# A change to a kernel

A Trainium2 kernel in raw Bass. Each change is traced through the code before it is run; then its result is given, and at the end why.

## The inputs

From the reference program:

~~~python
kernel_name = 'mk_xattn_ffn_d1_seqx_r2_40f416'
~~~

The reference program's inputs, by name, type and shape:

~~~text
x: float32 [4, 1024, 1024]
ctx_2048: float32 [4, 1024, 1024]
L0_xattn_gamma: float32 []
L0_ffn_U: float32 [8, 1024, 64]
L0_ffn_V: float32 [8, 64, 1024]
L0_ffn_W1: float32 [1024, 1024]
L0_ffn_b1: float32 [1024]
L0_ffn_W2: float32 [1024, 8]
L0_ffn_b2: float32 [8]
~~~

## The kernel

This version passes the check below. Parts that the changes do not touch are left out, as marked.

~~~python
from contextlib import ExitStack
import concourse.bass as bass
from concourse import mybir
F32 = mybir.dt.float32
F32R = mybir.dt.float32r
ALU = mybir.AluOpType
ACT = mybir.ActivationFunctionType
AX_X = mybir.AxisListType.X
P = 128
BANK = 512
FIRST = 4
EPS = 1e-5
class SbufMap:
    def __init__(self, nc, offset):
        self.nc, self.at = nc, offset
    def tensor(self, name, shape, dtype=F32):
        size = 4
        for n in shape[1:]:
            size *= n
        got = self.nc.alloc_sbuf_tensor_at(name, shape, dtype, offset=self.at)
        self.at += (size + 31) // 32 * 32
        assert self.at <= self.nc.sbuf_usable_end, name
        return got
def as_f32(tile):
    return tile.bitcast(F32)
def interleave(big, small, lead, rate):
# ... lines 27 to 29 left out
    while big or small:
        order += small[:rate]
        del small[:rate]
# ... lines 33 to 59 stand in the diff
    for b in range(4):
        under = SbufMap(nc, place.at)
# ... lines 62 to 64 left out
    q_hi, q_lo, k_hi, k_lo = ([place.tensor(f"{name}0", [P, L], F32R)] for name in ("q_hi", "q_lo", "k_hi", "k_lo"))
    for name, tiles in (("q_hi", q_hi), ("q_lo", q_lo), ("k_hi", k_hi), ("k_lo", k_lo)):
# ... lines 67 to 70 left out
    q32 = place.tensor("q32", [P, L])
    v_raw = place.tensor("v_raw", [P, JB, P])
    assert place.at == shared["nt_at"] + 8 * L * 4
# ... lines 74 to 83 stand in the diff
    first_rstd = [place.tensor(f"first_rstd{k}", [P, 1]) for k in range(FIRST)]
    first_neg_mean = [place.tensor(f"first_neg_mean{k}", [P, 1]) for k in range(FIRST)]
    first_shift = [place.tensor(f"first_shift{k}", [P, 1]) for k in range(FIRST)]
    gamma_col = place.tensor("gamma_col", [P, 1])
    stats = [place.tensor(f"stats{b}", [P, 12]) for b in range(2)]
    mean_var = [place.tensor(f"mean_var{b}", [P, 2]) for b in range(2)]
# ... lines 90 to 99 left out
    scores, attended = shared["scores"], shared["attended"]
# ... lines 101 to 107 stand in the diff
    s_negmean = sem("s_negmean")
    s_q32, s_qhi, s_qlo = sem("s_q32"), sem("s_qhi"), sem("s_qlo")
# ... lines 110 to 112 left out
    s_pthi, s_ptlo = sem("s_pthi"), sem("s_ptlo")
# ... lines 114 to 122 stand in the diff
    s_f_n = [sem(f"s_f_n{k}") for k in range(FIRST)]
    s_turn, s_hi, s_lo = shared["s_turn"], shared["s_hi"], shared["s_lo"]
    first_n = shared["first_n"]
# ... lines 126 to 128 left out
    def quarter_in(h, n, j, parity, lag):
        back = (j - lag) // JB
        at = (j - lag) % JB
        if isinstance(h, int) and h + back < 0 or isinstance(h, int) and h + back >= heads:
            return None
# ... lines 134 to 142 stand in the diff
        slot(heads - 1, (heads - 1) * JB, 1, False, True)
        return heads, heads * JB
    def sync(sp):
        def rows_of(h):
            return bass.ts(h, P)
        def load_x(h):
            sp.dma_start(x_raw[:], x[rows_of(h), :]).then_inc(s_x_in, 16)
        def load_k(h):
            sp.dma_start(k_raw[:], ctx[rows_of(h), :]).then_inc(s_k_in, 16)
# ... lines 152 to 154 left out
        def load_v_native(h, parity):
# ... lines 156 to 163 stand in the diff
            for pair in range(2):
# ... lines 165 to 168 left out
        def send_gain(h, half):
            sp.wait_ge(s_gain, h * 2 + half + 1)
            sp.dma_start(scratch[bass.ds(h * 2 + half, 1), :].rearrange("a (p j) -> (a p) j", p=P),
# ... lines 172 to 186 stand in the diff
            known = isinstance(h, int)
            if not first:
                gather(h - 1, n - JB, 1, 1 - parity)
# ... lines 190 to 205 stand in the diff
        load_v(0)
        for tile, dram in shared["loads"]:
            sp.dma_start(tile, dram).then_inc(s_pre, 16)
# ... lines 209 to 212 left out
        load_v_native(0, 0)
# ... lines 214 to 239 stand in the diff
            nc.gpsimd.tensor_tensor(q_scale[b][:], var_scaled[b][:], minus_half[:], ALU.pow).then_inc(s_qscale, 1)
            pool.wait_ge(s_negmean, h + 1)
            pool.wait_ge(s_qscale, h + 1)
            nc.gpsimd.tensor_tensor(q_shift[b][:], neg_mean[b][:], q_scale[b][:], ALU.mult).then_inc(s_qshift, 1)
        def low_keys(h, b):
            pool.wait_ge(s_khi, h + 1)
            nc.gpsimd.tensor_tensor(k_lo[b][:], k_raw[:], as_f32(k_hi[b][:]), ALU.subtract).then_inc(s_klo, 1)
# ... lines 247 to 255 stand in the diff
            count, half, q, _, parity = quarter
            keys = slice(*QUARTER_KEYS[q])
            pool.wait_ge(s_pthi, count + 1)
            nc.gpsimd.tensor_tensor(pt_lo[2 * parity + half][:, :, keys, :], pt[2 * parity + half][:, :, keys, :],
# ... lines 260 to 270 stand in the diff
            pool.wait_ge(s_f_rstd, k + 1)
# ... lines 272 to 290 stand in the diff
                    first_factor(0)
        nc.gpsimd.memset(minus_half[:], -0.5).then_inc(s_const, 1)
        nc.gpsimd.memset(shared["zero_col"][:], 0.0).then_inc(s_const, 1)
        nc.gpsimd.memset(ident[:], 0.0).then_inc(s_const, 1)
        pool.wait_ge(s_const, 3)
        nc.gpsimd.affine_select(out=ident[:], in_=ident[:], compare_op=ALU.not_equal, fill=1.0, base=0,
                                pattern=[[-1, P]], channel_multiplier=1).then_inc(s_const, 1)
# ... lines 298 to 300 left out
        for j in range(JB):
# ... lines 302 to 319 stand in the diff
        def high_probs(quarter):
            if quarter is None:
                return
            count, half, q, head, parity = quarter
# ... lines 324 to 329 left out
        def load_x(h):
            act.dma_start(x_raw[:], x[rows_of(h), :]).then_inc(s_x_in, 16)
        def load_k(h):
            act.dma_start(k_raw[:], ctx[rows_of(h), :]).then_inc(s_k_in, 16)
        def load_v(h):
            act.dma_start(v_raw[:, 0:SPLIT, :], ctx_t[rows_of(h), 0:SPLIT * P].rearrange("p (b d) -> p b d", d=P)
                         ).then_inc(s_v_in, 16)
# ... lines 337 to 345 stand in the diff
                act.wait_ge(s_blocks, s - 1)
            nc.scalar.activation(probs[j % 2][:], scores[j % 2][:], ACT.Exp, bias=neg_max[:, j:j + 1],
                                 accum_out=row_sum[b][:, j:j + 1]).then_inc(s_exp, 1)
        def queries(h, b):
            act.wait_ge(s_qshift, h + 1)
            if not (isinstance(h, int) and h == 0):
                act.wait_ge(s_qlo, h)
# ... lines 353 to 383 left out
        def slot(h, n, parity, first, last):
            known = isinstance(h, int)
            more = not (known and h + 2 >= heads)
            for j in range(JB):
# ... lines 388 to 403 left out
                if j == 5 and more:
                    act.wait_ge(s_q32, h + 2)
                    load_x(h + 2)
                if j == 5 and not first:
# ... lines 408 to 421 stand in the diff
                if last and j == 7:
# ... lines 423 to 427 left out
        def first_high(u):
            act.wait_ge(s_turn, u + 1)
            nc.scalar.activation(shared["nt_hi"][first_place(u)], first_turned[u % 2], ACT.Copy).then_inc(s_hi, 1)
        for j in range(4):
            high_probs(quarter_in(h, n, j, 0, HIGH_LAG))
            if j == 1:
                normalise_first(1)
# ... lines 435 to 446 stand in the diff
            if not (isinstance(s, int) and s < 2):
                pe.wait_ge(s_exp, s - 1)
            queries = slice(j * P, (j + 1) * P)
            for i, (q, k) in enumerate(((q_hi, k_hi), (q_hi, k_lo), (q_lo, k_hi))):
                if j == 0 and i == 0:
                    pe.wait_ge(s_qhi, h + 1)
# ... lines 453 to 457 left out
                for c in range(2):
                    last = mm(scores[j % 2][:, c * BANK:(c + 1) * BANK], q[b][:, queries],
                              k[b][:, c * BANK:(c + 1) * BANK], start=(i == 0), stop=(i == 2))
            last.then_inc(s_scores, 1)
        def attended_products(quarter):
# ... lines 463 to 465 left out
            at = 2 * b + half
            pe.wait_ge(s_ptlo, count + 1)
            if q == 0:
                if half == 0:
# ... lines 470 to 476 stand in the diff
                    v = v_lo if i == 2 else v_hi
                    moved = pt_lo[at][:, :, key, :] if i == 1 else hi[half][q][:, :, key - first_key, :]
# ... lines 479 to 496 left out
        pe.wait_ge(s_const, 4)
        h, n = over_heads(pe, slot)
        for j in range(JB):
            attended_products(quarter_in(h, n, j, 0, LAG))
# ... lines 501 to 515 stand in the diff
            nc.vector.tensor_reduce(neg_max[:, j:j + 1], scores[j % 2][:], AX_X, ALU.max,
# ... lines 517 to 523 left out
        def statistics(h, b, c):
            if c == 0:
                dve.wait_ge(s_x_in, h * 16 + 16)
            nc.vector.bn_stats(stats[b][:, 6 * c:6 * c + 6],
                               x_raw[:, c * BANK:(c + 1) * BANK]).then_inc(s_stat, 1)
        def variance(h, b):
            nc.vector.bn_aggr(mean_var[b][:], stats[b][:]).then_inc(s_stats, 1)
            dve.wait_ge(s_stats, h + 1)
            nc.vector.tensor_scalar(neg_mean[b][:], mean_var[b][:, 0:1], -1.0, None, ALU.mult).then_inc(s_negmean, 1)
            nc.vector.tensor_scalar(var_scaled[b][:], mean_var[b][:, 1:2], EPS, float(P),
                                    ALU.add, ALU.mult).then_inc(s_var, 1)
        def inverse_sums(h, half, b):
# ... lines 536 to 541 stand in the diff
                nc.vector.bn_stats(stats[k % 2][:, 6 * c:6 * c + 6],
                                   first_n[k][:, c * BANK:(c + 1) * BANK]).then_inc(s_f_stat, 1)
            dve.wait_ge(s_f_stat, 2 * k + 2)
            nc.vector.bn_aggr(first_mean_var[k][:], stats[k % 2][:]).then_inc(s_f_stats, 1)
            dve.wait_ge(s_f_stats, k + 1)
            nc.vector.tensor_scalar(first_neg_mean[k][:], first_mean_var[k][:, 0:1], -1.0, None,
                                    ALU.mult).then_inc(s_f_var, 1)
            nc.vector.tensor_scalar(first_var_eps[k][:], first_mean_var[k][:, 1:2], EPS, None,
                                    ALU.add).then_inc(s_f_var, 1)
        def low_first(u):
            dve.wait_ge(s_hi, u + 1)
            at = first_place(u)
# ... lines 554 to 560 stand in the diff
                    dve.wait_ge(s_stat, h * 2 + 4)
                if j == 0 and not first:
# ... lines 563 to 570 stand in the diff
                    inverse_sums(h, 0, parity)
                if j in (0, 1) and not last:
# ... lines 573 to 603 stand in the diff
    groups = tiles // GT
    KB = D // P
    E = shared["w2_raw"].shape[2]
# ... lines 607 to 612 left out
    w2_both = shared["w2_both"]
    w2_raw, b1_col, b2_row = shared["w2_raw"], shared["b1_col"], shared["b2_row"]
    place = SbufMap(nc, shared["end"])
    home = shared["first_n"]
# ... lines 617 to 622 left out
    low, after = SbufMap(nc, place.at), SbufMap(nc, place.at)
    hidden = [place.tensor(f"hidden{b}", [P, BANK]) for b in range(2)]
# ... lines 625 to 637 stand in the diff
    logit_part = place.tensor("logit_part", [P, GT, E])
    logits = place.tensor("logits", [P, GT, E])
# ... lines 640 to 645 left out
    assert place.at <= shared["top_at"]
    work, lt_ps, l_ps, y_ps = (shared[name] for name in ("work", "lt_ps", "l_ps", "y_ps"))
# ... lines 648 to 654 stand in the diff
    s_squares, s_nhi, s_nlo = sem("s_squares"), sem("s_nhi"), sem("s_nlo")
# ... lines 656 to 665 left out
    s_y, s_yadd = [sem(f"s_y{b}") for b in range(2)], sem("s_yadd")
# ... lines 667 to 674 left out
    def gathered(k):
# ... lines 676 to 684 stand in the diff
    v_ready = len(chunks)
    chunks += [(u_raw[:, k, :], u_hi[:, k, :], u_lo[:, k, :]) for k in range(RB)]
    def chunks_at(e):
        return range(2 * e + 1, min(2 * e + 3, len(chunks)))
    def weights_loaded(eng, n):
        if n == 0:
            eng.wait_ge(shared["s_w1_low"], 16 * len(shared["w1_low_loads"]))
        if n in shared["w1_high_firsts"]:
            eng.wait_ge(shared["s_w1_high"][shared["w1_high_firsts"].index(n)], 16)
        if n == KB:
            eng.wait_ge(shared["s_v_all"], 16 * len(shared["v_loads"]))
        if n == v_ready:
# ... lines 697 to 703 stand in the diff
                sp.wait_ge(s_out[b], g * 32 + (i // 4) * 16)
            sp.dma_start(result[b][:], x1[bass.ts(g * GT + i // 2, P), i % 2 * BANK:(i % 2 + 1) * BANK]
                         ).then_inc(s_res[b], 16)
# ... lines 707 to 718 left out
        def spread_alpha(g, r):
# ... lines 720 to 723 left out
            for e in range(2):
                sp.dma_start(alpha_wide[r % 2][64 * e:64 * e + 64, :],
                             alphas[bass.ds(g * E + (2 * r + e), 1), :].rearrange("a n -> (a n)")
# ... lines 727 to 746 stand in the diff
            for r in range(RB):
                spread_alpha(g, r)
            store(g, 0)
            for i in range(1, 5):
                if not last and i < 3:
                    gather(g, i + 1)
                store(g, i)
# ... lines 754 to 760 stand in the diff
            sp.wait_ge(s_out[b], groups * 32)
    def gpsimd(pool):
# ... lines 763 to 788 stand in the diff
                                 bias=b1_col[:, e:e + 1]).then_inc(s_relu, 1)
            act.wait_ge(s_relu, g * KB + (e + 1))
            nc.scalar.activation(ht_hi[e % 2][:], hidden[e % 2][:], ACT.Copy).then_inc(s_hhi, 1)
        def high_gated(g, r):
            act.wait_ge(s_gated, g * RB + (r + 1))
            nc.scalar.activation(gt_hi[:, r, :], gated[:, r, :], ACT.Copy).then_inc(s_ghi, 1)
        def high_n(g, k):
            if k == 0:
                act.wait_ge(s_v, g * RB + RB)
            act.wait_ge(s_n_in[k], g * GATHERS + GATHERS)
            nc.scalar.activation(tokens_of(nt_hi, k), gathered(k), ACT.Copy).then_inc(s_nhi, 1)
        def slot(g, first, last):
# ... lines 801 to 807 stand in the diff
            act.wait_ge(s_centred, g + 1)
            nc.scalar.activation(e_logits[:], centred[:], ACT.Exp).then_inc(s_exp, 1)
            act.wait_ge(s_at_turn, g + 1)
            nc.scalar.activation(alpha_t[:], lt_ps[0:GT * E, 0:P], ACT.Copy).then_inc(s_at, 1)
            for r in range(RB):
                high_gated(g, r)
# ... lines 814 to 823 stand in the diff
        def hidden_products(g, e):
            def product(k, i):
                if k == 0 and i == 0:
                    if e == 0 and isinstance(g, int) and g == 0:
                        pe.wait_ge(s_lo, LEAD)
# ... lines 829 to 919 left out
    def low_weights(n, dve):
        raw, hi, lo = chunks[n]
        dve.wait_ge(s_whi, n + 1)
        nc.vector.tensor_tensor(lo, raw, as_f32(hi), ALU.subtract).then_inc(s_wlo, 1)
    def vector_first(dve):
        dve.wait_ge(s_w2, 1)
        nc.vector.tensor_tensor(w2_both[:, :, E:2 * E], w2_raw[:], as_f32(w2_both[:, :, 0:E]),
                                ALU.subtract).then_inc(s_w2, 1)
# ... lines 928 to 943 stand in the diff
        def turn_squares(g, k, first):
# ... lines 945 to 980 left out
        def add_residual(g, i):
            dve.wait_ge(s_y[i % 2], g * GT + (i // 2 + 1))
            dve.wait_ge(s_res[i % 4], g * 32 + (i // 4 * 16 + 16))
            nc.vector.tensor_tensor(result[i % 4][:], y_ps[i % 2], result[i % 4][:],
                                    ALU.add).then_inc(s_yadd, 1)
        def slot(g, first, last):
            for e in range(KB):
# ... lines 988 to 990 left out
                if e in STATISTICS_AT and not last:
                    k = STATISTICS_AT.index(e)
                    statistics(g, k)
                    dve.wait_ge(s_stat, g * (2 * GT) + (2 * k + 2))
                if e in NORMALISED_AT and not last:
                    normalise(g, NORMALISED_AT.index(e))
                if e in SQUARES_AT and not last:
                    turn_squares(g, SQUARES_AT.index(e), first)
                low_hidden(g, e)
# ... lines 1000 to 1005 stand in the diff
# ... lines 1006 to 1009 left out
            for i in range(2 * GT):
                add_residual(g, i)
# ... lines 1012 to 1022 stand in the diff
    place = SbufMap(nc, (nc.sbuf_base + 31) // 32 * 32)
    shared = {
        "w2_raw": place.tensor("w2_raw", [P, KB, E]),
        "w2_both": place.tensor("w2_both", [P, KB, 2 * E], F32R),
        "b1_col": place.tensor("b1_col", [P, KB]),
        "b2_row": place.tensor("b2_row", [P, E]),
        "ident": place.tensor("ident", [P, P]),
# ... lines 1030 to 1045 left out
    shared["first_n"] = [place.tensor(f"first_n{k}", [P, D]) for k in range(FIRST)]
# ... lines 1047 to 1063 left out
    with ExitStack() as stack:
        def sem(name):
# ... lines 1066 to 1074 stand in the diff
        attended = shared["attended"] = [psum(f"attended{b}", [P, BANK]) for b in range(2)]
        halves = [slice(c * BANK, (c + 1) * BANK) for c in range(2)]
        shared["turned"] = [tile[:] for tile in spare]
        shared["spare"] = [tile[:].rearrange("p k n -> p (k n)") for tile in spare]
        shared["work"] = [scores[1][:, half] for half in halves]
# ... lines 1080 to 1110 stand in the diff
    from concourse.bass_utils import run_bass_kernel_spmd
    x = np.asarray(inputs["x"])
    ctx = np.asarray(inputs["ctx_2048"])
    B, S, D = x.shape
    heads = B * S // P
    U, V = np.asarray(inputs["L0_ffn_U"]), np.asarray(inputs["L0_ffn_V"])
    experts, _, rank = U.shape
    ctx_t = ctx.reshape(heads, P, 2, 2, D // P, P // 4).transpose(0, 5, 3, 2, 4, 1)
# ... lines 1119 to 1134 left out
    args = [nc.dram_tensor(name, a.shape, mybir.dt.from_np(a.dtype), kind="ExternalInput").ap()
            for name, a in arrays.items()]
    args.append(nc.dram_tensor("out", (B * S, D), F32, kind="ExternalOutput").ap())
# ... lines 1138 to 1140 left out
~~~

## The check

Each version is built for the chip and then run in the instruction-level simulator with its race detector on. The run must end, and the outputs must be finite and agree with the reference within bounds. A version can fail by a data race, a semaphore race, a deadlock, NaN or inf, wrong values, a read of memory that it has not written, or a refusal by the build. The simulator fills memory that was never written with NaN and refuses most reads of bytes that still belong to an earlier tile.

## Change 1, to the kernel above

~~~diff
--- before.py
+++ after.py
@@ -33,27 +33,26 @@
         order += big[:1]
         del big[:1]
     return order
-def attention(nc, sem, x, ctx, ctx_t, gamma, x1, scratch, shared):
+def attention(nc, sem, x, ctx, ctx_t, gamma, att, x1, scratch, shared):
     rows, L = x.shape
     heads = rows // P
     JB = L // P
     HALF = JB // 2
-    SPLIT = 5
+    SPLIT = 6
     NAT = JB - SPLIT
     QB = 4
     SB = P // QB
     LAG = 12
     LOW_LAG = 10
     HIGH_LAG = 9
-    QUARTER_KEYS = ((0, 1), (1, 2), (2, 3), (3, 5))
+    QUARTER_KEYS = ((0, 1), (1, 2), (2, 4), (4, 6))
     assert L == 2 * BANK and HALF * P == BANK
     place = SbufMap(nc, shared["loaded_at"])
     pb = [place.tensor(f"pb{b}", [P, QB * JB, HALF, SB]) for b in range(2)]
     hi = [[place.tensor(f"pt_hi{b}_{q}", [P, QB, hi_k - lo_k, P], F32R) for q, (lo_k, hi_k) in
            enumerate(QUARTER_KEYS)] for b in range(1)]
     top = SbufMap(nc, shared["top_at"])
-    x1_out = [top.tensor(f"x1_out{b}", [P, BANK]) for b in range(2)]
-    hi.append([(top if q < 2 else place).tensor(f"pt_hi1_{q}", [P, QB, hi_k - lo_k, P], F32R)
+    hi.append([(top if q < 3 else place).tensor(f"pt_hi1_{q}", [P, QB, hi_k - lo_k, P], F32R)
                for q, (lo_k, hi_k) in enumerate(QUARTER_KEYS)])
     assert place.at == shared["loaded_end"]
     pt, pt_lo = [], []
@@ -74,10 +73,10 @@
     v_hi = [place.tensor(f"v_hi{b}", [P, SPLIT, P], F32R) for b in range(2)]
     v_lo = [place.tensor(f"v_lo{b}", [P, SPLIT, P], F32R) for b in range(2)]
     v_nat = [place.tensor(f"v_nat{b}", [P, NAT, P]) for b in range(2)]
-    x_res = place.tensor("x_res", [P, L])
+    x_half = place.tensor("x_half", [P, BANK])
     probs = [place.tensor(f"probs{b}", [P, L]) for b in range(2)]
-    gain_row = [place.tensor(f"gain_row{b}", [P, BANK]) for b in range(2)]
-    scaled = [place.tensor(f"scaled{b}", [P, BANK]) for b in range(2)]
+    gain_row = place.tensor("gain_row", [P, BANK])
+    att_out = [place.tensor(f"att_out{b}", [P, BANK]) for b in range(2)]
     first_in_order = [place.tensor("first_in_order0", [P, L])] + shared["first_n"][:FIRST - 1]
     first_mean_var = [place.tensor(f"first_mean_var{k}", [P, 2]) for k in range(FIRST)]
     first_var_eps = [place.tensor(f"first_var_eps{k}", [P, 1]) for k in range(FIRST)]
@@ -101,7 +100,7 @@
     first_turned = shared["turned"]
     s_gamma = sem("s_gamma")
     s_x_in, s_k_in, s_v_in, s_vn_in = sem("s_x_in"), sem("s_k_in"), sem("s_v_in"), sem("s_vn_in")
-    s_res_in = [sem(f"s_res_in{b}") for b in range(2)]
+    s_res_in = sem("s_res_in")
     s_pre = shared["s_pre"]
     s_stat, s_stats, s_var, s_qscale, s_qshift = (sem("s_stat"), sem("s_stats"), sem("s_var"), sem("s_qscale"),
                                                   sem("s_qshift"))
@@ -114,9 +113,9 @@
     s_pv = shared["s_pv"]
     s_inv, s_gain = sem("s_inv"), sem("s_gain")
     s_gain_out = [sem(f"s_gain_out{b}") for b in range(2)]
-    s_gain_in = [sem(f"s_gain_in{b}") for b in range(2)]
-    s_scaled, s_added = sem("s_scaled"), shared["s_added"]
-    s_x1, s_const = shared["s_x1"], shared["s_const"]
+    s_gain_in, s_scaled, s_added = sem("s_gain_in"), sem("s_scaled"), sem("s_added")
+    s_att_out = shared["s_att_out"]
+    s_att, s_const = shared["s_att"], shared["s_const"]
     s_f_in = [sem(f"s_f_in{k}") for k in range(FIRST)]
     s_f_stat, s_f_stats, s_f_var, s_f_rstd = sem("s_f_stat"), sem("s_f_stats"), sem("s_f_var"), sem("s_f_rstd")
     s_f_shift = sem("s_f_shift")
@@ -134,9 +133,9 @@
         return n + (j - lag), at // 4, at % 4, h + back, (parity + back) % 2
     def over_heads(eng, slot):
         slot(0, 0, 0, True, False)
-        for h in range(1, 4):
+        for h in range(1, FIRST + 4):
             slot(h, h * JB, h % 2, False, False)
-        with eng.Fori(2, heads // 2 - 1) as pair:
+        with eng.Fori(FIRST // 2 + 2, heads // 2 - 1) as pair:
             slot(pair * 2, pair * (2 * JB), 0, False, False)
             slot(pair * 2 + 1, pair * (2 * JB) + JB, 1, False, False)
         slot(heads - 2, (heads - 2) * JB, 0, False, False)
@@ -156,8 +155,8 @@
             sp.dma_start(v_nat[parity][:], ctx_t[rows_of(h), SPLIT * P:].rearrange("p (b d) -> p b d", d=P)
                          ).then_inc(s_vn_in, 16)
         def load_residual(h, b):
-            half = slice(b * BANK, (b + 1) * BANK)
-            sp.dma_start(x_res[:, half], x[rows_of(h), half]).then_inc(s_res_in[b], 16)
+            sp.wait_ge(s_added, h * 2 + b)
+            sp.dma_start(x_half[:], x[rows_of(h), b * BANK:(b + 1) * BANK]).then_inc(s_res_in, 16)
         def gather(h, n, half, parity):
             sp.wait_ge(s_blocks, n + 4 * half + 4)
             dst = pt[2 * parity + half]
@@ -172,15 +171,21 @@
                           gain[half][:]).then_inc(s_gain_out[half], 16)
         def spread_gain(h, half):
             sp.wait_ge(s_gain_out[half], h * 16 + 16)
-            sp.dma_start(gain_row[half][:], scratch[bass.ds(h * 2 + half, 1), :].rearrange("a n -> (a n)")
-                          .partition_broadcast(P)).then_inc(s_gain_in[half], 16)
-        def store_x1(h, b):
-            sp.wait_ge(s_added, h * 2 + b + 1)
-            sp.dma_start(x1[rows_of(h), b * BANK:(b + 1) * BANK], x1_out[b][:]).then_inc(s_x1[b], 16)
+            sp.wait_ge(s_scaled, h * 2 + half)
+            sp.dma_start(gain_row[:], scratch[bass.ds(h * 2 + half, 1), :].rearrange("a n -> (a n)")
+                         .partition_broadcast(P)).then_inc(s_gain_in, 16)
+        def store_attended(h, b):
+            if isinstance(h, int) and h < FIRST:
+                sp.wait_ge(s_added, h * 2 + b + 1)
+                dst = x1
+            else:
+                sp.wait_ge(s_att_out, h * 2 + b + 1)
+                dst = att
+            sp.dma_start(dst[rows_of(h), b * BANK:(b + 1) * BANK], att_out[b][:]).then_inc(s_att[b], 16)
         def load_first(n):
             sp.wait_ge(s_scores, n)
             for b in range(2):
-                sp.wait_ge(s_x1[b], 16 * len(first_n))
+                sp.wait_ge(s_att[b], 16 * len(first_n))
             for k, tile in enumerate(first_n):
                 sp.dma_start(tile[:], x1[bass.ts(k, P), :]).then_inc(s_f_in[k], 16)
         def slot(h, n, parity, first, last):
@@ -190,16 +195,19 @@
             if last:
                 load_first(n)
             if not (known and h < 3):
-                store_x1(h - 3, 1)
+                store_attended(h - 3, 1)
+            if known and 2 <= h < FIRST + 2:
+                spread_gain(h - 2, 1)
+                load_residual(h - 2, 1)
             if not first:
                 send_gain(h - 1, 1)
-                spread_gain(h - 1, 0)
             gather(h, n, 0, parity)
             if not (known and h < 2):
-                store_x1(h - 2, 0)
+                store_attended(h - 2, 0)
             send_gain(h, 0)
-            if not first:
-                spread_gain(h - 1, 1)
+            if known and 1 <= h < FIRST + 1:
+                spread_gain(h - 1, 0)
+                load_residual(h - 1, 0)
         load_x(0)
         load_k(0)
         sp.dma_start(gamma_col[:], gamma.rearrange("a b -> (a b)").partition_broadcast(P)).then_inc(s_gamma, 16)
@@ -214,26 +222,20 @@
         h, n = over_heads(sp, slot)
         gather(h - 1, n - JB, 1, 1)
         send_gain(h - 1, 1)
-        spread_gain(h - 1, 0)
-        store_x1(h - 3, 1)
-        load_residual(h - 2, 1)
+        store_attended(h - 3, 1)
         sp.wait_ge(s_gather[0], heads * GATHERS)
         for tile, dram in shared["w1_low_loads"]:
             sp.dma_start(tile, dram).then_inc(shared["s_w1_low"], 16)
-        store_x1(h - 2, 0)
-        load_residual(h - 1, 0)
-        sp.wait_ge(s_scaled, h * 2 - 2)
-        spread_gain(h - 1, 1)
+        store_attended(h - 2, 0)
         sp.wait_ge(s_gather[1], heads * GATHERS)
         for k, (tile, dram) in enumerate(shared["w1_high_loads"]):
             sp.dma_start(tile, dram).then_inc(shared["s_w1_high"][k], 16)
-        store_x1(h - 2, 1)
-        load_residual(h - 1, 1)
-        store_x1(h - 1, 0)
+        store_attended(h - 2, 1)
+        store_attended(h - 1, 0)
         sp.wait_ge(s_pv, n)
         for tile, dram in shared["v_loads"]:
             sp.dma_start(tile, dram).then_inc(shared["s_v_all"], 16)
-        store_x1(h - 1, 1)
+        store_attended(h - 1, 1)
     def gpsimd(pool):
         def scale_of_queries(h, b):
             pool.wait_ge(s_var, h + 1)
@@ -247,9 +249,6 @@
         def low_values(h, b):
             pool.wait_ge(s_vhi, h + 1)
             nc.gpsimd.tensor_tensor(v_lo[b][:], v_raw[:, 0:SPLIT, :], as_f32(v_hi[b][:]), ALU.subtract).then_inc(s_vlo, 1)
-        def low_queries(h, b):
-            pool.wait_ge(s_qhi, h + 1)
-            nc.gpsimd.tensor_tensor(q_lo[b][:], q32[:], as_f32(q_hi[b][:]), ALU.subtract).then_inc(s_qlo, 1)
         def low_probs(quarter):
             if quarter is None:
                 return
@@ -260,11 +259,8 @@
                                     as_f32(hi[half][q][:]), ALU.subtract).then_inc(s_ptlo, 1)
         def add_residual(h, b):
             pool.wait_ge(s_scaled, h * 2 + b + 1)
-            pool.wait_ge(s_res_in[b], h * 16 + 16)
-            if not (isinstance(h, int) and h == 0):
-                pool.wait_ge(s_x1[b], h * 16)
-            nc.gpsimd.tensor_tensor(x1_out[b][:], x_res[:, b * BANK:(b + 1) * BANK], scaled[b][:],
-                                    ALU.add).then_inc(s_added, 1)
+            pool.wait_ge(s_res_in, (h * 2 + b) * 16 + 16)
+            nc.gpsimd.tensor_tensor(att_out[b][:], att_out[b][:], x_half[:], ALU.add).then_inc(s_added, 1)
         def first_factor(k):
             pool.wait_ge(s_f_var, 2 * k + 2)
             nc.gpsimd.tensor_tensor(first_rstd[k][:], first_var_eps[k][:], minus_half[:], ALU.pow).then_inc(s_f_rstd, 1)
@@ -272,19 +268,15 @@
             nc.gpsimd.tensor_tensor(first_shift[k][:], first_neg_mean[k][:], first_rstd[k][:],
                                     ALU.mult).then_inc(s_f_shift, 1)
         def slot(h, n, parity, first, last):
-            early = isinstance(h, int) and h < 2
+            own = isinstance(h, int) and 2 <= h < FIRST + 2
             for j in range(JB):
-                if j == 6 and not last:
-                    low_queries(h + 1, 1 - parity)
                 low_probs(quarter_in(h, n, j, parity, LOW_LAG))
-                if j == 0 and not (isinstance(h, int) and h < 3):
-                    add_residual(h - 3, 1)
                 if j == 2 and not last:
                     low_keys(h + 1, 1 - parity)
                 if j == 3 and not last:
                     scale_of_queries(h + 1, 1 - parity)
-                if j == 4 and not early:
-                    add_residual(h - 2, 0)
+                if j in (3, 7) and own:
+                    add_residual(h - 2, j // 4)
                 if j == 7:
                     low_values(h, parity)
                 if last and j == 6:
@@ -302,18 +294,17 @@
             if j == 0:
                 first_factor(1)
             low_probs(quarter_in(h, n, j, 0, LOW_LAG))
-            if j == 0:
-                add_residual(h - 3, 1)
-            if j == 1:
-                add_residual(h - 2, 0)
             if j in (1, 2):
                 first_factor(j + 1)
-            if j == 5:
-                add_residual(h - 2, 1)
         for j in range(2):
             low_probs(quarter_in(h + 1, n + JB, j, 1, LOW_LAG))
-        add_residual(h - 1, 0)
-        add_residual(h - 1, 1)
+    def take_attended(h, n, half, act):
+        act.wait_ge(s_pv, n + 4 * half + 4)
+        if not (isinstance(h, int) and h == 0):
+            act.wait_ge(s_att[half], h * 16)
+        nc.scalar.activation(att_out[half][:].rearrange("p (j a c) -> p a j c", j=HALF, c=SB),
+                             attended[half][:].rearrange("p (a j c) -> p a j c", j=HALF, c=SB),
+                             ACT.Copy).then_inc(s_att_out, 1)
     def scalar(act):
         def rows_of(h):
             return bass.ts(h, P)
@@ -337,9 +328,6 @@
         def load_v_native(h, parity):
             act.dma_start(v_nat[parity][:], ctx_t[rows_of(h), SPLIT * P:].rearrange("p (b d) -> p b d", d=P)
                          ).then_inc(s_vn_in, 16)
-        def load_residual(h, b):
-            half = slice(b * BANK, (b + 1) * BANK)
-            act.dma_start(x_res[:, half], x[rows_of(h), half]).then_inc(s_res_in[b], 16)
         def exps(s, j, b):
             act.wait_ge(s_max, s + 1)
             if not (isinstance(s, int) and s < 2):
@@ -408,14 +396,8 @@
                     if not (known and h < 2):
                         act.wait_ge(s_pv, n - JB)
                     load_v_native(h, parity)
-                if j == 6 and not first:
-                    if not (known and h < 2):
-                        act.wait_ge(s_added, h * 2 - 3)
-                    load_residual(h - 1, 0)
-                if j == 2 and not (known and h < 2):
-                    if not (known and h < 3):
-                        act.wait_ge(s_added, h * 2 - 4)
-                    load_residual(h - 2, 1)
+                if j in (1, 5) and not (known and h < 2):
+                    take_attended(h - 2, n - 2 * JB, j // 4, act)
                 if j == 4 and not last:
                     queries(h + 1, 1 - parity)
                     high_queries(h + 1, n + JB, 1 - parity)
@@ -435,12 +417,18 @@
             first_high(j)
             if j == 0:
                 gains(h - 1, 1)
+                take_attended(h - 2, n - 2 * JB, 0, act)
         normalise_first(2)
         normalise_first(3)
         for j in range(4, JB):
             high_probs(quarter_in(h, n, j, 0, HIGH_LAG))
             first_high(j)
+            if j == 5:
+                take_attended(h - 2, n - 2 * JB, 1, act)
         high_probs(quarter_in(h + 1, n + JB, 0, 1, HIGH_LAG))
+        take_attended(h - 1, n - JB, 0, act)
+    def scalar_end(act):
+        take_attended(heads - 1, (heads - 1) * JB, 1, act)
     def tensor(pe):
         mm = nc.tensor.matmul
         def score_products(s, j, h, b):
@@ -470,7 +458,7 @@
                     pe.wait_ge(s_vlo, h + 1)
                     pe.wait_ge(s_vn_in, h * 16 + 16)
                 if not (isinstance(h, int) and h == 0):
-                    pe.wait_ge(s_scaled, h * 2 + half - 1)
+                    pe.wait_ge(s_att_out, h * 2 + half - 1)
             first_key, end_key = QUARTER_KEYS[q]
             for key in range(first_key, end_key):
                 for i in range(3):
@@ -501,15 +489,6 @@
             turn_first(j)
         for j in range(4):
             attended_products(quarter_in(h + 1, n + JB, j, 1, LAG))
-    def scale_attended(h, n, half, dve):
-        dve.wait_ge(s_pv, n + 4 * half + 4)
-        dve.wait_ge(s_gain_in[half], h * 16 + 16)
-        if not (isinstance(h, int) and h == 0):
-            dve.wait_ge(s_added, h * 2 + half - 1)
-        nc.vector.tensor_tensor(scaled[half][:].rearrange("p (j a c) -> p a j c", j=HALF, c=SB),
-                                attended[half][:].rearrange("p (a j c) -> p a j c", j=HALF, c=SB),
-                                gain_row[half][:].rearrange("p (a c j) -> p a j c", j=HALF, c=SB),
-                                ALU.mult).then_inc(s_scaled, 1)
     def vector(dve):
         def maxima(s, j):
             dve.wait_ge(s_scores, s + 1)
@@ -536,6 +515,15 @@
             if not (isinstance(h, int) and h == 0):
                 dve.wait_ge(s_gain, h * 2 + half - 1)
             nc.vector.reciprocal(inv_sum[half][:], row_sum[b][:, half * HALF:(half + 1) * HALF]).then_inc(s_inv, 1)
+        def scale_attended(h, half):
+            dve.wait_ge(s_att_out, h * 2 + half + 1)
+            dve.wait_ge(s_gain_in, (h * 2 + half) * 16 + 16)
+            own = att_out[half][:].rearrange("p (j a c) -> p a j c", j=HALF, c=SB)
+            nc.vector.tensor_tensor(own, own, gain_row[:].rearrange("p (a c j) -> p a j c", j=HALF, c=SB),
+                                    ALU.mult).then_inc(s_scaled, 1)
+        def low_queries(h, b):
+            dve.wait_ge(s_qhi, h + 1)
+            nc.vector.tensor_tensor(q_lo[b][:], q32[:], as_f32(q_hi[b][:]), ALU.subtract).then_inc(s_qlo, 1)
         def first_statistics(k):
             dve.wait_ge(s_f_in[k], 16)
             for c in range(2):
@@ -554,7 +542,7 @@
             nc.vector.tensor_tensor(shared["nt_lo"][at], first_turned[u % 2], as_f32(shared["nt_hi"][at]),
                                     ALU.subtract).then_inc(s_lo, 1)
         def slot(h, n, parity, first, last):
-            early = isinstance(h, int) and h < 2
+            own = isinstance(h, int) and 2 <= h < FIRST + 2
             for j in range(JB):
                 maxima(n + j, j)
                 if j == 3 and not last:
@@ -563,8 +551,8 @@
                     blocks(n - 1, JB - 1, h - 1)
                 elif j > 0:
                     blocks(n + j - 1, j - 1, h)
-                if j in (2, 6) and not early:
-                    scale_attended(h - 2, n - 2 * JB, j // 4, dve)
+                if j in (3, 7) and own:
+                    scale_attended(h - 2, j // 4)
                 if j == 2 and not first:
                     inverse_sums(h - 1, 1, 1 - parity)
                 if j == 6:
@@ -573,31 +561,25 @@
                     statistics(h + 1, 1 - parity, j)
                 if j == 3 and not last:
                     variance(h + 1, 1 - parity)
+                if j == 6 and not last:
+                    low_queries(h + 1, 1 - parity)
                 if last and j in (5, 7):
                     first_statistics(j // 2 - 2)
         statistics(0, 0, 0)
         statistics(0, 0, 1)
         dve.wait_ge(s_stat, 2)
         variance(0, 0)
-        dve.wait_ge(s_qhi, 1)
-        nc.vector.tensor_tensor(q_lo[0][:], q32[:], as_f32(q_hi[0][:]), ALU.subtract).then_inc(s_qlo, 1)
+        low_queries(0, 0)
         h, n = over_heads(dve, slot)
         blocks(n - 1, JB - 1, h - 1)
-        scale_attended(h - 2, n - 2 * JB, 0, dve)
         inverse_sums(h - 1, 1, 1)
         first_statistics(2)
         first_statistics(3)
         dve.wait_ge(s_vlo, h)
-        for u in range(4):
+        for u in range(2 * FIRST):
             low_first(u)
-        scale_attended(h - 2, n - 2 * JB, 1, dve)
-        for u in range(4, 2 * FIRST):
-            low_first(u)
-        scale_attended(h - 1, n - JB, 0, dve)
-    def vector_end(dve):
-        scale_attended(heads - 1, (heads - 1) * JB, 1, dve)
-    return sync, gpsimd, scalar, tensor, vector, vector_end
-def mixture(nc, sem, x1, alphas, shared, out):
+    return sync, gpsimd, scalar, tensor, vector, scalar_end
+def mixture(nc, sem, x, att, x1, scratch, alphas, shared, out):
     rows, D = x1.shape
     tiles = rows // P
     GT = BANK // P
@@ -625,13 +607,17 @@
     ht_lo = [low.tensor(f"ht_lo{b}", [P, BANK], F32R) for b in range(2)]
     logits_t = after.tensor("logits_t", [2 * E, BANK])
     assert place.at == under.at
+    lent = SbufMap(nc, place.at)
     gt_hi = place.tensor("gt_hi", [P, RB, BANK], F32R)
+    gain_wide = lent.tensor("gain_wide", [P, D])
+    x_wide = [lent.tensor(f"x_wide{b}", [P, D]) for b in range(2)]
     alpha_wide = [place.tensor(f"alpha_wide{b}", [P, BANK]) for b in range(2)]
+    assert place.at == lent.at
     alpha_t = place.tensor("alpha_t", [GT * E, P])
     top = SbufMap(nc, shared["top_at"])
     result = [top.tensor(f"result{b}", [P, BANK]) for b in range(4)]
     ident, minus_half = shared["ident"], shared["minus_half"]
-    stats = place.tensor("stats2", [P, 12])
+    stats = [place.tensor(f"stats2{b}", [P, 12]) for b in range(2)]
     mean_var = [place.tensor(f"mean_var2{k}", [P, 2]) for k in range(GT)]
     var_eps = [place.tensor(f"var_eps{k}", [P, 1]) for k in range(GT)]
     rstd = [place.tensor(f"rstd{k}", [P, 1]) for k in range(GT)]
@@ -648,7 +634,9 @@
     value_ps = shared["spare"] + work
     s_u_in = sem("s_u_in")
     s_w2, s_whi, s_wlo = sem("s_w2"), sem("s_whi"), sem("s_wlo")
-    s_xin = [sem(f"s_xin{b}") for b in range(2)]
+    s_gain_wide, s_mult, s_sum = sem("s_gain_wide"), sem("s_mult"), sem("s_sum")
+    s_xin, s_x1 = ([sem(f"{name}{b}") for b in range(2)] for name in ("s_xin", "s_x1"))
+    s_x_wide = [sem(f"s_x_wide{b}") for b in range(2)]
     s_stat, s_stats, s_var, s_rstd, s_normed = (sem("s_stat2"), sem("s_stats2"), sem("s_var2"),
                                                 sem("s_rstd"), sem("s_normed"))
     s_turn, s_lo = shared["s_turn"], shared["s_lo"]
@@ -676,9 +664,9 @@
         return home[k][:].rearrange("p (a k c) -> p a k c", a=4, c=32)
     def tokens_of(nt, k):
         return nt[:, :, k * P:(k + 1) * P].rearrange("p k (a c) -> p a k c", c=32)
-    STATISTICS_AT = (1, 2, 5, 6)
-    NORMALISED_AT = (2, 3, 6, 7)
-    SQUARES_AT = (3, 4)
+    STATISTICS_AT = (2, 3)
+    NORMALISED_AT = (3, 4)
+    SQUARES_AT = (4, 5)
     cols = [slice(e * P, (e + 1) * P) for e in range(KB)]
     chunks = [(w1_raw[:, :, c], w1_hi[:, :, c], w1_lo[:, :, c]) for c in cols]
     chunks += [(v_raw[:, k:k + 2, :], v_hi[:, k:k + 2, :], v_lo[:, k:k + 2, :]) for k in range(0, KB, 2)]
@@ -697,7 +685,19 @@
             eng.wait_ge(s_u_in, 16)
     def sync(sp):
         def load(t, k):
-            sp.dma_start(home[k][:], x1[bass.ts(t, P), :]).then_inc(s_xin[k % 2], 16)
+            sp.dma_start(home[k][:], att[bass.ts(t, P), :]).then_inc(s_xin[k % 2], 16)
+        def load_gain(t, g, k):
+            if not (isinstance(g, int) and g == 0 and k == 0):
+                sp.wait_ge(s_mult, g * GT + k)
+            sp.dma_start(gain_wide[:], scratch[bass.ts(t, 2), :].rearrange("a n -> (a n)")
+                         .partition_broadcast(P)).then_inc(s_gain_wide, 16)
+        def load_x(t, g, k):
+            if k >= 2:
+                sp.wait_ge(s_sum, g * GT + (k - 1))
+            sp.dma_start(x_wide[k % 2][:], x[bass.ts(t, P), :]).then_inc(s_x_wide[k % 2], 16)
+        def store_x1(t, g, k):
+            sp.wait_ge(s_sum, g * GT + (k + 1))
+            sp.dma_start(x1[bass.ts(t, P), :], home[k][:]).then_inc(s_x1[k % 2], 16)
         def load_residual(g, i):
             b = i % 4
             if not (isinstance(g, int) and g == 0 and i < 4):
@@ -727,20 +727,34 @@
                              .partition_broadcast(64)).then_inc(s_wide[r % 2], 16)
         def slot(g, first, last):
             if not last:
+                t = g * GT + GT
+                if not first:
+                    sp.wait_ge(s_y[1], g * GT)
+                load_gain(t, g, 0)
+                for k in range(2):
+                    load_x(t + k, g, k)
                 for k in range(2):
                     if first:
                         sp.wait_ge(s_turn, LEAD)
                     else:
                         sp.wait_ge(s_n_in[k + 2], g * GATHERS)
-                    load(g * GT + (GT + k), k)
+                    load(t + k, k)
                 if first:
-                    sp.wait_ge(shared["s_pv"], tiles * KB)
                     sp.dma_start(u_raw[:], shared["u_dram"]).then_inc(s_u_in, 16)
+                load_gain(t + 1, g, 1)
+                store_x1(t, g, 0)
+                load_x(t + 2, g, 2)
+                load_gain(t + 2, g, 2)
+                store_x1(t + 1, g, 1)
+                load_x(t + 3, g, 3)
                 gather(g, 0)
                 gather(g, 1)
                 for k in range(2, GT):
                     sp.wait_ge(s_n_in[k - 2], g * GATHERS + GATHERS)
-                    load(g * GT + (GT + k), k)
+                    load(t + k, k)
+                load_gain(t + 3, g, 3)
+                store_x1(t + 2, g, 2)
+                store_x1(t + 3, g, 3)
             for i in range(4):
                 load_residual(g, i)
             store_alpha(g)
@@ -754,7 +768,7 @@
                 load_residual(g, i + 3)
             for i in range(5, 2 * GT):
                 store(g, i)
-        for s in shared["s_x1"]:
+        for s in shared["s_att"]:
             sp.wait_ge(s, 16 * tiles)
         over_groups(sp, slot)
         for b in range(4):
@@ -763,26 +777,43 @@
         def factor(g, k):
             pool.wait_ge(s_var, g * GT + (k + 1))
             nc.gpsimd.tensor_tensor(rstd[k][:], var_eps[k][:], minus_half[:], ALU.pow).then_inc(s_rstd, 1)
+        def scale_and_add(g, k):
+            pool.wait_ge(s_xin[k % 2], g * 32 + (k // 2 * 16 + 16))
+            pool.wait_ge(s_gain_wide, (g * GT + k) * 16 + 16)
+            halves = home[k][:].rearrange("p (h j q) -> p h j q", h=2, q=P)
+            nc.gpsimd.tensor_tensor(halves, halves, gain_wide[:].rearrange("p (h q j) -> p h j q", h=2, q=P),
+                                    ALU.mult).then_inc(s_mult, 1)
+            pool.wait_ge(s_x_wide[k % 2], g * 32 + (k // 2 * 16 + 16))
+            pool.wait_ge(s_mult, g * GT + (k + 1))
+            nc.gpsimd.tensor_tensor(home[k][:], home[k][:], x_wide[k % 2][:], ALU.add).then_inc(s_sum, 1)
         def low_n(g, k):
             pool.wait_ge(s_nhi, g * GT + (k + 1))
             nc.gpsimd.tensor_tensor(tokens_of(nt_lo, k), gathered(k), as_f32(tokens_of(nt_hi, k)),
                                     ALU.subtract).then_inc(s_nlo, 1)
         def slot(g, first, last):
             if not last:
-                for k in range(GT):
-                    factor(g, k)
+                for pair in range(2):
+                    for k in range(2 * pair, 2 * pair + 2):
+                        scale_and_add(g, k)
+                    for k in range(2 * pair, 2 * pair + 2):
+                        factor(g, k)
                 for k in range(GT):
                     low_n(g, k)
         over_groups(pool, slot)
+    def high_weights(n, act):
+        raw, hi, lo = chunks[n]
+        weights_loaded(act, n)
+        nc.scalar.activation(hi, raw, ACT.Copy).then_inc(s_whi, 1)
+    def scalar_first(act):
+        act.wait_ge(shared["s_pre"], 16 * len(shared["loads"]))
+        nc.scalar.activation(w2_both[:, :, 0:E], w2_raw[:], ACT.Copy).then_inc(s_w2, 1)
+        act.wait_ge(shared["s_pv"], KB * (tiles - 1))
+        high_weights(0, act)
     def scalar(act):
-        def split_weights(n):
-            raw, hi, lo = chunks[n]
-            weights_loaded(act, n)
-            nc.scalar.activation(hi, raw, ACT.Copy).then_inc(s_whi, 1)
         def high_hidden(g, e):
             act.wait_ge(s_hidden, g * KB + (e + 1))
             if isinstance(g, int) and g == 0 and e == 0:
-                act.wait_ge(shared["s_added"], 2 * tiles)
+                act.wait_ge(shared["s_att_out"], 2 * tiles)
             if not (isinstance(g, int) and g == 0 and e < 2):
                 act.wait_ge(s_route, g * KB + (e - 1))
             nc.scalar.activation(hidden[e % 2][:], work[e % 2], ACT.Relu,
@@ -801,7 +832,7 @@
             for e in range(KB):
                 if first:
                     for n in chunks_at(e):
-                        split_weights(n)
+                        high_weights(n, act)
                 high_hidden(g, e)
             act.wait_ge(s_route, g * KB + KB)
             nc.scalar.activation(logits_t[:], lt_ps[0:2 * E, :], ACT.Copy).then_inc(s_lt_out, 1)
@@ -814,10 +845,6 @@
             if not last:
                 for k in range(GT):
                     high_n(g, k)
-        act.wait_ge(shared["s_pre"], 16 * len(shared["loads"]))
-        nc.scalar.activation(w2_both[:, :, 0:E], w2_raw[:], ACT.Copy).then_inc(s_w2, 1)
-        act.wait_ge(shared["s_pv"], KB * (tiles - 1))
-        split_weights(0)
         over_groups(act, slot)
     def tensor(pe):
         mm = nc.tensor.matmul
@@ -928,16 +955,18 @@
         low_weights(0, dve)
     def vector(dve):
         def statistics(g, k):
-            b = k % 2
-            dve.wait_ge(s_xin[b], g * 32 + (k // 2 * 16 + 16))
+            dve.wait_ge(s_sum, g * GT + (k + 1))
             for c in range(2):
-                nc.vector.bn_stats(stats[:, 6 * c:6 * c + 6],
+                nc.vector.bn_stats(stats[k % 2][:, 6 * c:6 * c + 6],
                                    home[k][:, c * BANK:(c + 1) * BANK]).then_inc(s_stat, 1)
-        def variance(g, k):
-            nc.vector.bn_aggr(mean_var[k][:], stats[:]).then_inc(s_stats, 1)
+        def variance(g, k, others=None):
+            nc.vector.bn_aggr(mean_var[k][:], stats[k % 2][:]).then_inc(s_stats, 1)
             dve.wait_ge(s_stats, g * GT + (k + 1))
+            if others is not None:
+                dve.wait_ge(s_stat, others)
             nc.vector.tensor_scalar(var_eps[k][:], mean_var[k][:, 1:2], EPS, None, ALU.add).then_inc(s_var, 1)
         def normalise(g, k):
+            dve.wait_ge(s_x1[k % 2], g * 32 + (k // 2 * 16 + 16))
             dve.wait_ge(s_rstd, g * GT + (k + 1))
             nc.vector.tensor_scalar(home[k][:], home[k][:], mean_var[k][:, 0:1], rstd[k][:],
                                     ALU.subtract, ALU.mult).then_inc(s_normed, 1)
@@ -1000,6 +1029,14 @@
                 if e in STATISTICS_AT and not last:
                     variance(g, k)
             softmax(g)
+            if not last:
+                statistics(g, 2)
+                dve.wait_ge(s_stat, g * (2 * GT) + 6)
+                statistics(g, 3)
+                variance(g, 2, g * (2 * GT) + 8)
+                variance(g, 3)
+                normalise(g, 2)
+                normalise(g, 3)
             gate(g, 0)
             gate(g, 1)
             low_gated(g, 0)
@@ -1012,11 +1049,12 @@
                 if i < 2 and not last:
                     turn_squares(g, i + 2, first)
         over_groups(dve, slot)
-    return sync, gpsimd, scalar, tensor, vector, vector_first
+    return sync, gpsimd, scalar, tensor, vector, scalar_first, vector_first
 def cross_attention_and_mixture(nc, x, ctx, ctx_t, gamma, u_t, v_t, w1, b1_t, w2, b2, out):
     D, KR = v_t.shape
     E = w2.shape[1]
     KB, RB = D // P, KR // P
+    att = nc.dram_tensor("attended_rows", tuple(x.shape), F32, kind="Internal").ap()
     x1 = nc.dram_tensor("x1", tuple(x.shape), F32, kind="Internal").ap()
     alphas = nc.dram_tensor("alphas", (x.shape[0] // BANK * E, BANK), F32, kind="Internal").ap()
     scratch = nc.dram_tensor("gains", (2 * x.shape[0] // P, BANK), F32, kind="Internal").ap()
@@ -1066,9 +1104,9 @@
             return stack.enter_context(nc.semaphore(name))
         def psum(name, shape):
             return stack.enter_context(nc.psum_tensor(name, shape, F32))
-        for name in ("s_pre", "s_const", "s_pv", "s_added", "s_turn", "s_hi", "s_lo", "s_w1_low", "s_v_all"):
+        for name in ("s_pre", "s_const", "s_pv", "s_att_out", "s_turn", "s_hi", "s_lo", "s_w1_low", "s_v_all"):
             shared[name] = sem(name)
-        shared["s_x1"] = [sem(f"s_x1{b}") for b in range(2)]
+        shared["s_att"] = [sem(f"s_att{b}") for b in range(2)]
         shared["s_w1_high"] = [sem(f"s_w1_high{k}") for k in range(len(shared["w1_high_loads"]))]
         scores = shared["scores"] = [psum(f"scores{b}", [P, 2 * BANK]) for b in range(2)]
         spare = [psum(f"spare{b}", [P, 4, P]) for b in range(2)]
@@ -1080,31 +1118,32 @@
         shared["lt_ps"] = scores[0][:, halves[0]]
         shared["l_ps"] = scores[0][:, halves[1]].rearrange("p (i n) -> p i n", n=P)
         shared["y_ps"] = [tile[:] for tile in attended]
-        parts = (attention(nc, sem, x, ctx, ctx_t, gamma, x1, scratch, shared), mixture(nc, sem, x1, alphas, shared, out))
+        *attention_parts, scalar_end = attention(nc, sem, x, ctx, ctx_t, gamma, att, x1, scratch, shared)
+        *mixture_parts, scalar_first, vector_first = mixture(nc, sem, x, att, x1, scratch, alphas, shared, out)
         block = stack.enter_context(nc.Block())
         @block.sync
         def _(sp):
-            for sync, *_ in parts:
-                sync(sp)
+            attention_parts[0](sp)
+            mixture_parts[0](sp)
         @block.gpsimd
         def _(pool):
-            for _, gpsimd, *_ in parts:
-                gpsimd(pool)
+            attention_parts[1](pool)
+            mixture_parts[1](pool)
         @block.scalar
         def _(act):
-            for _, _, scalar, *_ in parts:
-                scalar(act)
+            attention_parts[2](act)
+            scalar_first(act)
+            scalar_end(act)
+            mixture_parts[2](act)
         @block.tensor
         def _(pe):
-            for *_, tensor, _, _ in parts:
-                tensor(pe)
+            attention_parts[3](pe)
+            mixture_parts[3](pe)
         @block.vector
         def _(dve):
-            (*_, attention_vector, attention_end), (*_, mixture_vector, mixture_first) = parts
-            attention_vector(dve)
-            mixture_first(dve)
-            attention_end(dve)
-            mixture_vector(dve)
+            attention_parts[4](dve)
+            vector_first(dve)
+            mixture_parts[4](dve)
 def kernel(**inputs):
     import numpy as np
     import concourse.bacc as bacc
~~~

### Trace

1. Hunks in order.
 - `attention` gains `att`. `SPLIT` goes from 5 to 6 and `QUARTER_KEYS` changes. `x1_out` is dropped, and `hi[1]` q2 moves to `top`.
 - `x_res` becomes `x_half`, `gain_row` becomes single, and `scaled` becomes `att_out`. `s_res_in` and `s_gain_in` become single. `s_att` and `s_att_out` replace `s_x1` and `s_added` in `shared`.
 - `over_heads` unrolls heads 1 to 7.
 - SP: `load_residual` and `spread_gain` run for heads 0..3 only. `store_attended` writes `x1` (h < 4) or `att`. Four spread/residual calls leave the tail.
 - Pool adds in place. `low_queries` moves to DVE. ACT takes `attended` out of PSUM, and DVE scales only 4 heads.
 - Mixture: `gain_wide` and `x_wide` are lent from `gt_hi`/`alpha_wide`. New semaphores are `s_gain_wide`, `s_mult`, `s_sum`, `s_x1` and `s_x_wide`. Pool gets `scale_and_add`, statistics are retimed, and `high_hidden` waits `s_att_out`. The block bodies are reordered.

2. Space. `pt_hi` costs 2048 bytes per key. Before: hi[0] 5 keys + 3 keys of hi[1] in `place` = 16384. After: 6 + 2 keys = 16384, so `assert place.at == shared["loaded_end"]` holds. `top`: before 4096 + 2 keys = 8192, after 4 keys = 8192. Lent area: 3 × 4096 = 12288. With E = 8 and experts `2 * r + e`, RB = 4, so `gt_hi` 8192 + `alpha_wide` 4096 = 12288, and `assert place.at == lent.at` holds. The sizes of `pt_lo` are left out, so the attention total cannot be formed.

3. Does the new SP order deadlock for the first heads? Slot 2: `spread_gain(0, 1)` waits `s_scaled >= 1`, from DVE slot 2, j = 3. That needs `s_gain_in >= 16` (spread in slot 1) and `s_att_out >= 1` (ACT slot 2, j = 1). ACT needs pv of head 0 half 0, which PE's LAG of 12 finishes at slot 1, j = 7. `gather(2, n, 0)` behind it would wait for DVE's `blocks` of j = 3 in any case. `load_residual(0, 1)` waits `s_added >= 1`, Pool slot 2, j = 3. At slot end `spread_gain(1, 0)` waits `s_scaled >= 2`, DVE j = 7, whose gain was already issued. No cycle.

4. Buffer reuse of `att_out`. `take_attended(h)` waits `s_att[half] >= h * 16`, so the store of h-1 has finished reading. At h = 4 this is 64, four stores to `x1`. PE waits `s_att_out >= h * 2 + half - 1`, exactly the count after the take of h-1. ACT may read PSUM and write fp32 SBUF. Both close.

5. `low_queries` on DVE at j = 6 waits `s_qhi >= h + 2` for the next head. ACT produces it at j = 4 from `s_qshift`, fed by DVE's `variance` at j = 3. The chain comes before the wait, so this is safe.

6. Tail order. ACT: `gains(h - 1, 1)`, take(heads-2, 0), take(heads-2, 1), take(heads-1, 0), `scalar_first`, then the last take. That last take waits `s_att[1] >= (heads - 1) * 16`, from `store_attended(h - 2, 1)`, which SP issues after the gathers. PE's last half waits for take(heads-2, 1), which comes earlier on ACT. It proceeds.

7. Mixture waits. `load_gain` k waits `s_mult >= g*4 + k`, so `gain_wide` and its single semaphore are serialised. `load_x` k = 2, 3 wait `s_sum`. From the second slot on `sp.wait_ge(s_y[1], g * GT)` frees `gt_hi`. `gate` follows `statistics(g, 3)`, which waits `s_sum >= g*4 + 4`, so ACT's write of `gt_hi` follows Pool's reads. `spread_alpha` follows `store_x1(t + 3, g, 3)`. Home tiles are overwritten by `normalise` only after `s_x1`. A later residual read of `x1` is ordered through `s_normed`. These close.

8. Index check. `scratch[bass.ts(t, 2), :]` is rows 2t and 2t+1, the rows `send_gain` writes as `h * 2 + half`. The `(h q j) -> h j q` view matches the `(a c j)` order used before. Values agree.

9. Who orders the write of those rows before the new read? `send_gain` ends `.then_inc(s_gain_out[half], 16)`. The reader that waited was `spread_gain`: `sp.wait_ge(s_gain_out[half], h * 16 + 16)`. It now runs for h < FIRST only. `load_gain` waits `s_mult` alone, and `s_gain_out` is a local of `attention`, so the mixture cannot name it.

10. Could another wait cover it? Before reusing `gain[half]`, ACT's `gains` (left out) would have to wait for the previous head's send, which could cover heads up to heads-2. For head heads-1 there is no later `gains`. The printed SP tail is `send_gain(h - 1, 1)`, `store_attended(...)`, loads, and the mixture opens with waits on `s_att` only. `scalar_end` has no such wait. Nothing printed therefore observes `s_gain_out` at heads × 16.

11. Does the shared queue order them? The Trainium skill's page "DMA: Bandwidth & Descriptors" says two DMAs through one queue are not ordered: a DMA that reads what an earlier one wrote needs that one's completion semaphore waited on first. The same page says a strongly ordered increment follows earlier writes on its engine, so on silicon the later 16-engine stores probably hide the gap. The kernel still has no wait on the producer's semaphore. Rows 2·heads-2 and 2·heads-1 are read by `load_gain` of the last tile with no such edge.

12. The last send also reads `gain[half]` in SBUF unobserved. If a mixture tile covers those bytes, that is a second conflict. The placement is left out.

13. `high_hidden` at g = 0 waits `s_att_out >= 2 * tiles`, where it waited `s_added`. `s_att_out` marks the end of ACT's own copy, not the end of the store DMA reading `att_out[1]`. If `hidden` covers `att_out`, as the old wait on the readers of `scaled` hints, ACT may overwrite it while that store is in flight. The exact offsets are left out, so this stays possible only.

14. Weighing. Deadlock, index and printed space checks close. The strongest fault is the removed `s_gain_out` wait for the last head's gain rows in DRAM, present on every schedule. The `att_out`/`hidden` conflict would also be a data race and might be met earlier. The forecast is a data race. Doubt remains over whether the detector credits same-queue order and over the left-out lines.

Verdict before the run: it fails with a data race (chance of passing: 38 in 100).

### Result

The version passed the check. It also gave the right result on a Trainium2 chip.

## Why change 1 passed

A near version failed with a data race:

~~~text
RaceCondition: Single-core race (core 0)
READ(att_out1_112) without proper synchronization with prior op WRITE(att_out1_112) which is Pool instruction #81, but this READ is only synchronized with Pool instructions through #78. The current op is SDMA packets on HWDGE queue of SP (qSPDynamicHW) engines 0,1,2,3,4,5,6,7,8,9,10,11,12,13,14,15 (#140 on engine 0).
Prior Instruction I-1202 :  PL TensorTensor wait:S[s_res_in]>=128 out=[dt.float32@att_out1_112_set:[[512, 128], [1, 512]]] in=[dt.float32@att_out1_112_set:[[512, 128], [1, 512]], dt.float32@x_half_107_set:[[512, 128], [1, 512]]] op=AluOpType.add  update:S[s_added]++1
[cut]
~~~

From that version to this one (the hunks that bear on the fault; 7 others are left out):

~~~diff
--- before.py
+++ after.py
@@ -134,7 +134,7 @@
     def over_heads(eng, slot):
         slot(0, 0, 0, True, False)
-        for h in range(1, FIRST + 2):
+        for h in range(1, FIRST + 4):
             slot(h, h * JB, h % 2, False, False)
-        with eng.Fori(FIRST // 2 + 1, heads // 2 - 1) as pair:
+        with eng.Fori(FIRST // 2 + 2, heads // 2 - 1) as pair:
             slot(pair * 2, pair * (2 * JB), 0, False, False)
             slot(pair * 2 + 1, pair * (2 * JB) + JB, 1, False, False)
~~~

The riskiest place is the Python-time choice in `store_attended`. `if isinstance(h, int) and h < FIRST` picks `s_added` and `x1`; anything else, a loop register included, picks `s_att_out` and `att`. So every slot that stores head 0 to 3 must be unrolled. The latest is `store_attended(h - 3, 1)` at h = 6. `for h in range(1, FIRST + 4)` unrolls heads 1 to 7, and `Fori(FIRST // 2 + 2, ...)` starts at head 8, where h - 3 = 5.

The near version unrolled only 1 to 5 and began its loop at pair 3, head 6. There h - 3 is a register whose value is 3, so the store waited `s_att_out >= 8`, ACT's copy, and skipped `s_added >= 8`. The message names this pair: a queue read of `att_out1` against the Pool add that waited `S[s_res_in]>=128`, which is (3·2+1)·16+16, head 3, half 1. The store would also have gone to `att`, leaving that half of head 3's `x1` rows unwritten for `load_first`; that consequence is not run.

The deciding rule, that a register never passes the `isinstance` test, comes from the code. The missing order comes from the message.

The trace in hindsight. Steps 10, 11 and 14 went wrong. Step 9 is right that `load_gain` has no direct wait on `s_gain_out`, but the later steps took that lack as a race. `send_gain(h - 1, 1)` is issued on SP before `store_attended(h - 1, 1)`, and the mixture opens with `for s in shared["s_att"]: sp.wait_ge(s, 16 * tiles)`. Step 11 itself recalled that a strongly ordered increment lands after every earlier write from its SDMA engine. The 128-partition store uses all 16 engines, so its full count covers the earlier gain write. That closes the suspicion by the skill's rule, yet the step called it only probable hiding. The same wait answers step 12.

Step 1 miscounted the calls that leave the SP tail: the diff removes five, two of `spread_gain` and three of `load_residual`, not four. It listed "unrolls heads 1 to 7", but no step tested that bound against `h < FIRST` and `h - 3`, the real risk. Step 13 treated the last `att_out` store as possibly open; the run reported nothing there, and the printed lines do not show why. Step 7's "ordered through `s_normed`" is not shown by a printed wait.

To carry over. When a helper branches on `isinstance(h, int)` and a partly unrolled loop calls it with a lag, check that the largest lag at the first rolled head is past the special range. Before calling a DMA write unobserved, check whether the full count of a later DMA on the same queue, posted by all 16 engines, already covers it.
